# A change to a kernel

A Trainium2 kernel in raw Bass. Each change is traced through the code before it is run; then its result is given, and at the end why.

## The inputs

The reference program's inputs, by name, type and shape:

~~~text
x: float32 [3125, 64]
src: int32 [100000]
dst: int32 [100000]
edge_attr_128: float32 [100000, 128]
edge_attr_64: float32 [100000, 64]
edge_type_32: int32 [100000]
L0_gnn_relation_weight: float32 [32, 64, 64]
L0_gnn_res_w1: float32 [64, 64]
L0_gnn_res_w2: float32 [64, 64]
L2_gnn_W_f: float32 [256, 64]
L2_gnn_b_f: float32 [64]
L2_gnn_W_s: float32 [256, 64]
L2_gnn_b_s: float32 [64]
L3_gnn_W1l: float32 [64, 320]
L3_gnn_b1l: float32 [320]
L3_gnn_W1r: float32 [64, 320]
L3_gnn_b1r: float32 [320]
L3_gnn_att1: float32 [5, 64]
L3_gnn_bias1: float32 [64]
L3_gnn_W2l: float32 [64, 320]
L3_gnn_b2l: float32 [320]
L3_gnn_W2r: float32 [64, 320]
L3_gnn_b2r: float32 [320]
L3_gnn_att2: float32 [5, 64]
L3_gnn_bias2: float32 [64]
L3_gnn_Wfc: float32 [64, 64]
L3_gnn_bfc: float32 [64]
~~~

## The kernel

This version passes the check below. Parts that the changes do not touch are left out, as marked.

~~~python
from contextlib import ExitStack, contextmanager
import concourse.bass as bass
from concourse import mybir
P = 128
N, D = 3125, 64
E = 100000
R = 32
H = 5
HD = H * D
DE = 128
NB = N // 125
NR = P * NB
# ... lines 13 to 17 left out
K = 28
NCH = J // K
CE = 128
CH = EP // CE
# ... lines 22 to 25 left out
NT = 57
S = NT * TS
SP = 95
SQ = S // SP
assert S >= CH + N // WD + 1 and SP * SQ == S and NB % WD == 0
EG = 4
CW = P * EG
NC = EP // CW
WN = NB
NWIN = N // WN
WC = WN * H
LP, LQ = 108, 3
LS = LP * LQ
U = 6
FP = 16
assert LS >= NC + NWIN + 1 and LS % (2 * U) == 0 and NC % 2 == 0
WR = 42
# ... lines 43 to 45 left out
KC = 12
# ... lines 47 to 50 left out
CR, CQ = 112, J // 112
PN, BP = 4, 8
NP = 1568
assert NP >= J + N // PN + 1 and NP % (BP * NCH) == 0 and NP % CR == 0 and PN * R == P
assert CR * CQ == J and NK * KC == JX and NK % 2 == 0 and 3 * WR <= P and XC >= NWR and XC <= CR
# ... lines 56 to 61 left out
class Chain:
    def __init__(self, eng, sem):
        self.eng, self.sem, self.n, self.turn = eng, sem, 0, None
    def count(self):
        return self.n if self.turn is None else self.turn + self.n
# ... lines 67 to 70 left out
    def wait(self, at=None):
        self.eng.wait_ge(self.sem, self.count() if at is None else at)
# ... lines 73 to 75 left out
    def begin(self, i, each):
        self.before, self.each, self.turn = self.n, each, i * each
    def end(self, turns):
        assert self.n - self.before == self.each, (self.n - self.before, self.each)
        self.n = self.before + self.each * turns
        self.turn = None
class Space:
# ... lines 83 to 87 left out
    def ps(self, name, shape, dt=f32):
        return self.ctx.enter_context(self.nc.psum_tensor(self.own(name), shape, dt))
# ... lines 90 to 110 left out
def setup(nc, g, a):
# ... lines 112 to 122 left out
    with phase(nc) as s:
# ... lines 124 to 129 left out
        psR = s.ps("psR", [P, 2, 256])
        loaded = s.sem("loaded")
        cleared = s.sem("cleared")
        made = s.sem("made")
# ... lines 134 to 200 left out
def gather_columns(pool, table, width, index, stage, buf, c, i, k, done, staged):
    c.link(pool.tensor_copy(stage[:, k, :], index[:, bass.ds((i * 2 + k) * K, K)]))
    pool.sem_inc(staged, 1)
    for j in range(K):
        pool.indirect_dma_start(buf[:, k, j, 0:width] if width == buf.shape[3] else buf[:, k, j, D:2 * D], None,
                                table, bass.IndirectOffsetOnAxis(stage[:, k, j:j + 1], 0)).then_inc(done[k], 16)
def first_tables(nc, g, a):
    g.hpST, g.same = g.pairs.sb("hpST", [P, J], i32), g.pairs.sb("same", [P, NP])
    g.pair_rel, g.pair_base = g.pairs.sb("pair_rel", [1, NP], i32), g.pairs.sb("pair_base", [1, NP // BP], i32)
    g.last_pair = g.pairs.sb("last_pair", [1, J], i32)
    g.colsT, g.iotaB = g.hot.sb("colsT", [P, 2, S], bf16), g.hot.sb("iotaB", [P, P], bf16)
    PT = NP // CR
    with phase(nc) as t:
# ... lines 214 to 216 left out
        psT, psH = t.ps("psT", [D, 2, 512]), t.ps("psH", [P, 2, 1024])
# ... lines 218 to 224 left out
        last, last_i = t.sb("last", [CR, CQ]), t.sb("last_i", [CR, CQ], i32)
        upto, pair_i, pair = t.sb("upto", [CR, J]), t.sb("pair_i", [CR, PT + 1], i32), t.sb("pair", [CR, PT + 1])
        column, same = t.sb("column", [CR, PT + 1]), t.sb("same_p", [CR, PT])
# ... lines 228 to 237 left out
        win, begin = t.sb("win", [P, CH]), t.sb("begin", [P, CH])
# ... lines 239 to 241 left out
        before = t.sb("before", [P, max(SQ, PT) + 1, CH], bf16)
# ... lines 243 to 246 left out
        psX = t.ps("psX", [P, 2, 512])
        loaded, made, dve, cols, wide, spread, cols_turned, taken, rows_in, grouped, group_out = (
            t.sem(n) for n in ("loaded", "made", "dve", "cols", "wide", "spread", "cols_turned", "taken", "rows_in",
                               "grouped", "group_out"))
        got_rows, got_keys = t.pool_sem(g, 0), t.pool_sem(g, 1)
        chunks_of = lambda ap: ap.rearrange("(p q e) -> p q e", p=CR, e=CE)
        with nc.Block() as block:
            @block.sync
            def _(sp):
# ... lines 256 to 271 left out
                sp.dma_start(g.pair_same.rearrange("(p t) -> p t", p=CR), same[:, :]).then_inc(place_out, 16)
                sp.dma_start(g.pair_group.rearrange("(p t) -> p t", p=CR), pgroup_i[:, :]).then_inc(place_out, 16)
                sp.wait_ge(place_out, 32)
                sp.dma_start(g.same[:, :], g.pair_same.partition_broadcast(P)).then_inc(place_in, 16)
                sp.dma_start(g.pair_rel[:, :], g.pair_group.rearrange("(o n) -> o n", o=1)).then_inc(place_in, 16)
# ... lines 277 to 310 left out
            def _(pe):
                for b in range(NB):
# ... lines 313 to 317 left out
                    for h in range(2):
                        if b >= 1:
                            pe.wait_ge(half_out[h], b)
                        for q in range(2):
                            end = pe.matmul(psH[:, h, q * 512:(q + 1) * 512], xT[:, b % 2, :],
                                            w[:, (2 * h + q) * 512:(2 * h + q + 1) * 512], start=True, stop=True)
                        end.then_inc(half_made[h], 1)
                    if b == 1:
                        pe.wait_ge(wide, 1)
                        for q in range(7):
                            at = (q % 4) * (CH // 7)
                            end = pe.matmul(psX[:, q // 4, at:at + CH // 7], ones[0:CH // 7, :], diag[:, q, :],
                                            start=True, stop=True)
                        end.then_inc(spread, 1)
                pe.wait_ge(hidden, 1)
                pe.wait_ge(cols, 1)
                for q in range(CQ):
                    end = pe.transpose(psX[:, q // 4, (q % 4) * CR:(q % 4 + 1) * CR], hps[:, q, :], g.ident[0:CR, 0:CR])
                end.then_inc(turned, 1)
# ... lines 337 to 374 left out
            def _(v):
# ... lines 376 to 382 left out
                c.mark(v.tensor_copy(begin[:, :], chunk_i[:, :, :].rearrange("p q c -> p (q c)")))
# ... lines 384 to 404 left out
                c.link(v.tensor_tensor(begin[:, :], begin[:, :], win[:, :], ALU.add))
                def chunks(out, bounds, at, rows, n):
                    c.link(v.tensor_tensor(before[0:rows, 0:n, :], bounds[0:rows, :].unsqueeze(1).to_broadcast([rows, n, CH]),
                                           at[:, :].unsqueeze(2).to_broadcast([rows, n, CH]), ALU.is_le))
                    c.link(v.tensor_reduce(out[:, :], before[0:rows, 0:n, :], X, ALU.add))
                    c.link(v.tensor_scalar(out[:, :], out[:, :], -1.0, None, ALU.add))
                chunks(chG, begin, stepG, SP, SQ)
# ... lines 412 to 415 left out
                c.link(v.tensor_tensor(before[0:CR, 0:PT + 1, :], upto[:, :].unsqueeze(1).to_broadcast([CR, PT + 1, J]),
                                       pair[:, :].unsqueeze(2).to_broadcast([CR, PT + 1, J]), ALU.is_lt))
                c.link(v.tensor_reduce(column[:, :], before[0:CR, 0:PT + 1, :], X, ALU.add))
                c.link(v.tensor_scalar(column[:, :], column[:, :], float(J - 1), None, ALU.min))
                c.mark(v.tensor_copy(column_i[:, :], column[:, 1:PT + 1]))
                c.mark(v.tensor_tensor(same[:, :], column[:, 1:PT + 1], column[:, 0:PT], ALU.is_equal))
# ... lines 422 to 424 left out
                chunks(chR, begin, stepR, SP, SQ + 1)
# ... lines 426 to 446 left out
                c.link(v.tensor_copy(g.pair_base[:, :], g.pair_rel[:, 0:NP:BP]))
                rel = g.pair_rel[:, :].rearrange("o (b i) -> o b i", i=BP)
                c.mark(v.tensor_tensor(rel, rel, g.pair_base[:, :].unsqueeze(2).to_broadcast([1, NP // BP, BP]), ALU.subtract))
# ... lines 450 to 454 left out
                for q in range(CQ):
                    c.mark(v.tensor_copy(g.hpST[:, q:J:CQ], psX[:, q // 4, (q % 4) * CR:(q % 4 + 1) * CR]))
                c.wait()
                v.sem_inc(hidden_out, 1)
                for q in range(SQ):
                    v.wait_ge(cols_turned, q + 1)
                    v.tensor_copy(g.colsT[:, 0, q * SP:(q + 1) * SP], psX[:, q % 2, 0:SP])
                    v.tensor_copy(g.colsT[:, 1, q * SP:(q + 1) * SP], psX[:, q % 2, P:P + SP]).then_inc(taken, 1)
                v.wait_ge(taken, SQ)
# ... lines 464 to 470 stand in the diff
        self.hot = s.sb("hot", [P, 2, 2 * TS, P], bf16)
        self.tile = s.sb("tile", [P, 2, NB, TC], bf16)
        self.ps, self.iota = s.ps("psA", [P, self.RING, 512]), s.ps("ps_iota", [P, P])
        self.hot_made, self.hot_used, self.stored = (
            [s.sem(f"{n}{k}") for k in range(2)] for n in ("hot_made", "hot_used", "tile_stored"))
        self.counted, self.moved = s.sem("counted"), s.sem("moved")
    def one_hots(self, c, v, tile, k, turn):
        v.wait_ge(self.hot_used[k], turn + 1)
        at = bass.ds(tile * TS, TS) if not isinstance(tile, int) else slice(tile * TS, (tile + 1) * TS)
        c.link(v.tensor_copy(self.cols[:, k], self.g.colsT[:, :, at]))
        v.tensor_tensor(self.hot[:, k], self.cols[:, k].rearrange("p n s -> p (n s)").unsqueeze(2).to_broadcast([P, 2 * TS, P]),
                        self.iota[:, :].unsqueeze(1).to_broadcast([P, 2 * TS, P]), ALU.is_equal).then_inc(self.hot_made[k], 1)
# ... lines 483 to 487 left out
    def products(self, pe, before, r, n, turn):
        NG, GS, k = self.NG, self.GS, r % 2
        if n == 0:
            pe.wait_ge(self.hot_made[k], turn + 1)
        pe.wait_ge(self.moved, before * NG + n + 1)
        for j in range(min(GS, TS - n * GS)):
            st = n * GS + j
            last = pe.matmul(self.ps[:, (r * NG + n) % self.RING, j * TC:(j + 1) * TC], self.hot[:, k, st, :],
                             self.hot[:, k, TS + st, 0:TC], start=True, stop=True)
        last.then_inc(self.counted, 1)
        if n == NG - 1:
            pe.wait_ge(self.counted, before * NG + NG)
            pe.sem_inc(self.hot_used[k], 1)
    def act_begin(self, act):
        act.sem_inc(self.moved, self.RING)
        for k in range(2):
            act.sem_inc(self.stored[k], 16)
    def move(self, act, before, r, n, turn):
# ... lines 506 to 508 left out
        act.wait_ge(self.counted, before * self.NG + n + 1)
        act.activation(self.tile[:, k, :, n * self.GS * WD:(n * self.GS + m) * WD],
                       self.ps[:, (r * self.NG + n) % self.RING, 0:m * TC].rearrange("p (s a) -> p a s", a=NB),
                       ACT.Copy).then_inc(self.moved, 1)
    def store(self, sp, before, k):
        sp.wait_ge(self.moved, before * self.NG + (self.NG + self.RING))
        at = bass.ds(before * P, P) if not isinstance(before, int) else slice(before * P, (before + 1) * P)
        sp.dma_start(self.g.adj[at, :], self.tile[:, k].rearrange("p a c -> p (a c)")).then_inc(self.stored[k], 16)
    def sp_end(self, sp):
        sp.wait_ge(self.stored[0], ((NT + 1) // 2 + 1) * 16)
        sp.wait_ge(self.stored[1], (NT // 2 + 1) * 16)
def relation_rows(nc, g, a):
    M = NP // BP // NCH
# ... lines 522 to 535 stand in the diff
        dve_c, copied, staged, numbered, laned, told = (
            s.sem(n) for n in ("dve_c", "copied", "staged", "numbered", "laned", "told"))
        paired, neared, hot_ready, chained = (s.sem(n) for n in ("paired", "neared", "hot_ready", "chained"))
        tiles = Tiles(nc, g, s)
        batch = lambda i, n: i * (2 * M) + n
        blocks = g.hpx[0:NR * R, :].rearrange("(n r) c -> r n c", r=PN * R)
        with nc.Block() as block:
            @block.sync
            def _(sp):
                for k in range(2):
                    sp.sem_inc(run_out[k], 16)
                def load_locs(x, k):
# ... lines 548 to 554 stand in the diff
                        x = i * 2 + k
                        base = nc.values_load_multi_w_load_instructions(
                            g.pair_base[0:1, bass.ds(x * M, M)], engines=[mybir.EngineType.SP], min_val=0, max_val=NR // PN - BP,
                            skip_runtime_bounds_check_because="bounded where the table is made")[1]
                        for m in range(M):
                            n = k * M + m
                            sp.wait_ge(paired, batch(i, n) + 1)
                            sp.dma_start(window[:, n % 2], blocks[:, bass.ds(base[m], BP), 0:D]).then_inc(window_in[n % 2], 16)
                            if m == 2:
                                if not (last and k == 1):
                                    sp.wait_ge(hot_ready, x * M + 1)
                                    load_locs(x + 1, 1 - k)
                                if not (first and k == 0):
                                    tiles.store(sp, i * TB + (2 * k - 1), 1)
                            if m == 4 and not (first and k == 0):
                                store_runs(x - 1, 1 - k)
                            if m == 6:
                                tiles.store(sp, i * TB + 2 * k, 0)
                load_locs(0, 0)
                turn(0, True, False)
                with sp.Fori(1, LAST) as i:
                    turn(i, False, False)
                turn(LAST, False, True)
                tiles.store(sp, NT - 2, 1)
                store_runs(NCH - 1, 1)
                tiles.store(sp, NT - 1, 0)
                tiles.sp_end(sp)
                for k in range(2):
                    sp.wait_ge(run_out[k], (NCH // 2 + 1) * 16)
            @block.gpsimd
            def _(pool):
                c = Chain(pool, copied)
                pool.iota(lane_i[:, :], pattern=[[1, 1]], base=0, channel_multiplier=-1).then_inc(numbered, 1)
                with pool.Fori(0, NCH // 2) as i:
                    c.begin(i, 2)
                    for k in range(2):
                        pool.wait_ge(t_out[k], i * 16 + 16)
                        pool.wait_ge(x_out[k], i * 16 + 16)
                        gather_columns(pool, g.hpx, 2 * D, g.hpST, stage, rows, c, i, k, got, staged)
                c.end(NCH // 2)
            @block.tensor
# ... lines 596 to 618 stand in the diff
            def _(act):
                for k in range(2):
                    act.sem_inc(t_out[k], 16)
                    act.sem_inc(x_out[k], 16)
                tiles.act_begin(act)
                act.wait_ge(laned, 1)
                def pair_hots(i, n):
                    k, m = divmod(n, M)
                    if m == 0:
                        act.wait_ge(locs_in[k], i * 16 + 16)
                    act.wait_ge(paired, batch(i, n) + 1)
                    act.activation(near[:, n % 2, :], locs[:, k, m * W:(m + 1) * W], ACT.Abs, bias=lane[:, 0:1]).then_inc(neared, 1)
                    act.wait_ge(neared, batch(i, n) + 1)
                    act.activation(hot[:, n % 2, :], near[:, n % 2, :], ACT.Relu, bias=1.0, scale=-1.0).then_inc(hot_ready, 1)
                def turn(i, last):
                    for n in range(2 * M):
                        k, m = divmod(n, M)
                        if n + 1 < 2 * M:
# ... lines 637 to 639 left out
                        for at in (2 * m, 2 * m + 1):
                            r, part = 2 * k + at // Tiles.NG, at % Tiles.NG
                            tiles.move(act, i * TB + r, r, part, i * (TB // 2) + r // 2)
                        if m == M - 1:
# ... lines 644 to 649 left out
                pair_hots(0, 0)
                with act.Fori(0, LAST) as i:
                    turn(i, False)
                turn(LAST, True)
                for part in range(Tiles.NG):
                    tiles.move(act, NT - 1, 0, part, NT // 2)
                for k in range(2):
                    act.wait_ge(t_out[k], (NCH // 2 + 1) * 16)
                    act.wait_ge(x_out[k], (NCH // 2 + 1) * 16)
# ... lines 659 to 671 stand in the diff
                        v.wait_ge(told, i * 2 + k + 1)
                        v.wait_ge(run_out[k], i * 16 + 16)
# ... lines 674 to 697 stand in the diff
    with phase(nc) as s:
        dst_z, ef, t = (s.sb(n, [P, B, K, D]) for n in ("dst_z", "ef", "t_z"))
        sc, sj, rows = s.sb("sc", [P, B, K]), s.sb("sj", [P, J]), s.sb("score_r", [CR, CQ, CE])
        psS = s.ps("psS", [P, 2, 512])
        hotP, hotB = s.sb("hotP", [P, 2, K, P], bf16), s.sb("hotB", [P, 2, K, NB], bf16)
        cols, w = s.sb("cols", [P, 2, 2, K], bf16), s.sb("w", [P, 10, NB])
        dstF, dstP, dstB = s.sb("dstF", [P, J]), s.sb("dstP", [P, J]), s.sb("dstB", [P, J])
        iotaI, iotaB = s.sb("iotaI", [P, P], i32), s.sb("iotaB", [P, P], bf16)
        nodeI, nodeF = s.sb("nodeI", [P, NB], i32), s.sb("nodeF", [P, NB])
        ones, lower, zero = s.sb("ones", [P, P]), s.sb("lower", [P, P]), s.sb("zero", [P, P], bf16)
        psC, psE = s.ps("psC", [P, 512]), s.ps("psE", [P, 512])
        hot, counted = ([s.sem(f"{n}{k}") for k in range(2)] for n in ("hot", "counted"))
        made, dve, degrees, total, before, sq, sqd = (
            s.sem(n) for n in ("made", "dve", "degrees", "total", "before", "sq", "sqd"))
# ... lines 712 to 715 left out
        def load_dst(eng, engine, x, k, lo):
            at = nc.values_load_multi_w_load_instructions(
                g.last_pair[0:1, bass.ds(x * K + lo, HK)], engines=[engine], min_val=0, max_val=NP - 1,
                skip_runtime_bounds_check_because="bounded where the table is made")[1]
# ... lines 720 to 722 left out
        with nc.Block() as block:
            @block.sync
            def _(sp):
                with sp.Fori(0, TURNS) as i:
                    for k in range(B):
# ... lines 728 to 732 left out
                        load_dst(sp, mybir.EngineType.SP, x, k, 0)
# ... lines 734 to 749 left out
            def _(act):
                for k in range(B):
                    load_dst(act, mybir.EngineType.Activation, k, k, HK)
                def turn(i, last):
                    for k in range(B):
# ... lines 755 to 757 left out
                        if not last:
                            load_dst(act, mybir.EngineType.Activation, x + B, k, HK)
                with act.Fori(0, TURNS - 1) as i:
# ... lines 761 to 765 left out
            def _(v):
# ... lines 767 to 776 left out
                def count(i, k):
# ... lines 778 to 781 left out
                    v.tensor_tensor(hotP[:, h], cols[:, h, 0, :].unsqueeze(2).to_broadcast([P, K, P]),
                                    iotaB[:, :].unsqueeze(1).to_broadcast([P, K, P]), ALU.is_equal).then_inc(hot[h], 1)
                    v.tensor_tensor(hotB[:, h], cols[:, h, 1, :].unsqueeze(2).to_broadcast([P, K, NB]),
                                    iotaB[:, 0:NB].unsqueeze(1).to_broadcast([P, K, NB]), ALU.is_equal).then_inc(hot[h], 1)
# ... lines 786 to 808 left out
                with v.Fori(0, TURNS - 1) as i:
                    c.begin(i, 2 * B)
# ... lines 811 to 814 left out
                c.end(TURNS - 1)
                turn(TURNS - 1, True)
                for h in range(2):
                    v.wait_ge(turned, h + 1)
                    lo, hi = (0, 4) if h == 0 else (4, CQ)
                    end = v.tensor_copy(rows[:, lo:hi, :], psS[0:CR, h, 0:(hi - lo) * CE].rearrange("r (q e) -> r q e", e=CE))
                end.then_inc(moved, 1)
                deg, cum, tot, start, has = (w[:, n, :] for n in range(5))
                t1, q, cross, end, t2 = (w[:, n, :] for n in range(5, 10))
# ... lines 824 to 833 left out
                v.wait_ge(before, 1)
                c.link(v.tensor_copy(tot[:, 1:2], psE[:, 0:1]))
                c.link(v.tensor_scalar(end, cum, tot[:, 1:2], -1.0, ALU.add, ALU.add))
                c.mark(v.tensor_scalar(g.nothas[:, :], has, -1.0, 1.0, ALU.mult, ALU.add))
                c.link(v.scalar_tensor_tensor(start, deg, -1.0, end, ALU.mult, ALU.add))
                c.link(v.tensor_scalar(start, start, 1.0, None, ALU.add))
                c.link(v.tensor_scalar(q, end, 1.0 / J, -(0.5 - 0.5 / J), ALU.mult, ALU.add))
# ... lines 841 to 845 left out
                c.link(v.tensor_scalar(t2, end, -float(EP), None, ALU.add))
# ... lines 847 to 858 left out
            def _(pe):
# ... lines 860 to 863 left out
                with pe.Fori(0, NCH // 2) as i:
                    for h in range(2):
                        pe.wait_ge(hot[h], i * 2 + 2)
# ... lines 867 to 872 left out
                pe.wait_ge(scored, NCH)
                for q in range(CQ):
                    end = pe.transpose(psS[0:CR, q // 4, (q % 4) * CE:(q % 4 + 1) * CE], sj[:, q * CR:(q + 1) * CR], g.ident[:, :])
                    if q in (3, CQ - 1):
                        end.then_inc(turned, 1)
                pe.wait_ge(made, 5)
                pe.wait_ge(total, 1)
                pe.matmul(psE[:, 0:1], lower[:, :], w[:, 2, 0:1], start=True, stop=True).then_inc(before, 1)
def carry_over(nc, g, s, heads, first, last, out, combine):
# ... lines 882 to 885 left out
    ps = s.ps("ps_carry", [P, 2, P])
    pt = s.ps("ps_carried", [P, 2, D])
    ready, turned, scanned, back, chain = (s.sem(f"carry_{n}") for n in ("ready", "turned", "scanned", "back", "chain"))
    with nc.Block() as block:
        @block.vector
        def _(v):
# ... lines 892 to 901 left out
            v.tensor_tensor_scan(left[0:heads, 1:P + 1], flag[0:heads, 0, :], ps[0:heads, 0, :], neutral, op, combine)
            v.tensor_tensor_scan(right[0:heads, 0:P][:, ::-1], flag[0:heads, 1, ::-1], ps[0:heads, 1, ::-1], neutral,
# ... lines 904 to 907 left out
        def _(pe):
            pe.transpose(ps[0:heads, 0, :], last, g.ident[:, :])
            pe.transpose(ps[0:heads, 1, :], first, g.ident[:, :]).then_inc(turned, 1)
# ... lines 911 to 913 left out
def softmax(nc, g, heads, selfs=None):
    for stage, combine in (("max", ALU.max), ("sum", ALU.add)):
        with phase(nc) as s:
# ... lines 917 to 939 left out
            with nc.Block() as block:
                @block.vector
                def _(v):
                    c = Chain(v, chain)
                    c.n = (3 if stage == "max" else 0) + 5 * heads
                    if stage == "max":
# ... lines 946 to 949 left out
                        if selfs is not None:
# ... lines 951 to 954 left out
                    else:
# ... lines 956 to 959 left out
                        if selfs is not None:
# ... lines 961 to 963 left out
                        if selfs is not None:
                            c.mark(v.tensor_tensor(selfs, selfs, total[:, :, :], ALU.mult))
                        c.link(v.tensor_tensor(g.score[:, 0:heads, :], g.score[:, 0:heads, :], total[:, :, :], ALU.mult))
                if stage == "max":
                    @block.scalar
                    def _(act):
                        act.wait_ge(shifted, 1)
                        if selfs is not None:
                            act.activation(selfs, selfs, ACT.Exp).then_inc(exped, 1)
                        act.activation(g.score[:, 0:heads, :], g.score[:, 0:heads, :], ACT.Exp).then_inc(exped, 1)
def scan_columns(v, out, data, prev, cont, first, last):
    for f in range(first, last):
        end = v.tensor_tensor_scan(out[:, :, f], cont, data[:, :, f], prev[:, f:f + 1], ALU.mult, ALU.add)
    return end
class Sums:
    def __init__(self, g, s, queue_sems):
        self.g = g
        self.msg, self.sums = (s.sb(n, [P, 2, D, K]) for n in ("msg", "sums"))
        self.flags = s.ps("flags", [P, 512])
# ... lines 983 to 1014 left out
    def store_all(self, eng):
        for k in range(2):
            eng.sem_inc(self.free[k], 1)
        with eng.Fori(0, NCH // 2) as i:
# ... lines 1019 to 1022 left out
def weighted_sums(nc, g):
    with phase(nc) as s:
        rows, ws = s.sb("rows", [P, 2, K, D]), s.sb("ws", [P, 2, K])
        sums = Sums(g, s, [s.pool_sem(g, k) for k in range(2)])
        flags = s.ps("flags_w", [P, 2, 512])
# ... lines 1028 to 1030 left out
        with nc.Block() as block:
            @block.sync
            def _(sp):
                with sp.Fori(0, NCH // 2) as i:
# ... lines 1035 to 1040 left out
            def _(v):
# ... lines 1042 to 1069 left out
                before = c.n
                with v.Fori(0, NCH // 2 - 1) as i:
                    c.begin(i, 8)
                    c.turn = i * 8 + before
                    c.n = 0
                    turn(i, False)
                    c.n += before
                c.end(NCH // 2 - 1)
                turn(NCH // 2 - 1, True)
                sums.dve_end(c, v)
            @block.scalar
            def _(act):
# ... lines 1082 to 1102 left out
                with act.Fori(0, NCH // 2 - 1) as i:
                    turn(i, False)
                turn(NCH // 2 - 1, True)
# ... lines 1106 to 1110 left out
class NodeSums:
    def __init__(self, nc, g, s, out):
        self.g, self.out = g, out
        self.part, self.carried = s.sb("part", [P, NB, D]), s.sb("carried", [P, 2, D])
# ... lines 1115 to 1122 left out
    def carries(self, pool):
        pool.wait_ge(self.kept, 16)
        for b in range(NB):
            pool.indirect_dma_start(self.part[:, b, :], None, self.g.carry,
                                    bass.IndirectOffsetOnAxis(self.g.idxCar[:, b:b + 1], 0)).then_inc(self.got_c, 16)
    def add(self, v):
        v.wait_ge(self.got_e, 16 * NB)
        v.wait_ge(self.got_c, 16 * NB)
        v.tensor_tensor(self.out[:, :, :], self.out[:, :, :], self.part[:, :, :], ALU.add).then_inc(self.chain, 1)
# ... lines 1132 to 1150 left out
def sums_and_tables(nc, g, a, out):
    with phase(nc) as s:
        sums = NodeSums(nc, g, s, out)
        ps1, ps5 = s.ps("ps1", [P, 512]), s.ps("ps5", [P, 5, 512])
# ... lines 1155 to 1182 left out
def node_linear(nc, g, srcs, weights, out):
    with phase(nc) as s:
        S, nout = len(srcs), out.shape[3]
        kin = srcs[0].shape[2]
        xT = s.sb("xT", [kin, 2, S, P])
        psT = s.ps("psT", [kin, 2, 512])
        psZ = s.ps("psZ", [P, 2, 512])
        turned, ready, made, evac = (s.sem(n) for n in ("turned", "ready", "made", "evac"))
# ... lines 1191 to 1218 left out
def layernorm(v, c, data, tmp, stat, var_ready, std_ready, at=1):
# ... lines 1220 to 1229 left out
def root(act, stat, var_ready, std_ready, at=1):
    act.wait_ge(var_ready, at)
    act.activation(stat[:, 2, :], stat[:, 1, :], ACT.Sqrt).then_inc(std_ready, 1)
def relation_output(nc, g, a, nbh):
    with phase(nc) as s:
# ... lines 1235 to 1238 left out
        ps = s.ps("psw", [D, 2, D])
        loaded, turned, chain, var_ready, std_ready = (s.sem(n) for n in ("loaded", "wturned", "chain", "var", "std"))
        with nc.Block() as block:
# ... lines 1242 to 1246 left out
            def _(pe):
                pe.wait_ge(loaded, 32)
                for n in range(2):
                    last = pe.transpose(ps[:, n, :], wr[:, n, :], g.ident[0:D, 0:D])
                last.then_inc(turned, 1)
            @block.vector
            def _(v):
# ... lines 1254 to 1257 left out
                c.link(v.tensor_copy(wT[:, :, :], ps[:, :, :]))
# ... lines 1259 to 1273 left out
class StepJoins:
    def __init__(self, g, t, joins, dinv2):
        self.g, self.joins, self.dinv2 = g, joins, dinv2
        self.group, self.own = t.sb("group_b", [TC, NT, TS]), t.sb("group_own", [TC, NT])
        self.diff_i, self.row_i = t.sb("diff_i", [TC, TC], i32), t.sb("row_i", [TC, 1], i32)
        self.diff, self.fifth, self.row = t.sb("diff", [TC, TC]), t.sb("fifth", [TC, TC]), t.sb("row_f", [TC, 1])
        self.later, self.last = t.sb("later", [TC, TC]), t.sb("last", [TC, TC])
        self.mine, self.equal, self.cross = t.sb("mine", [TC, TS]), t.sb("equal", [TC, NT, TS]), t.sb("cross", [TC, NT, TS])
        self.loaded, self.made, self.dve = t.sem("groups_in"), t.sem("joins_made"), t.sem("joins_dve")
# ... lines 1283 to 1288 left out
    def vector(self, v):
        group, own, diff, fifth, row = self.group, self.own, self.diff, self.fifth, self.row
        later, last, mine, equal, cross = self.later, self.last, self.mine, self.equal, self.cross
# ... lines 1292 to 1304 left out
        c.link(v.tensor_tensor(equal[:, :, :], group[:, :, :], mine[:, :].unsqueeze(1).to_broadcast([TC, NT, TS]), ALU.mult))
        c.link(v.tensor_reduce(own[:, :], equal[:, :, :], X, ALU.add))
        c.mark(v.tensor_tensor(equal[:, :, :], group[:, :, :], own[:, :].unsqueeze(2).to_broadcast([TC, NT, TS]), ALU.is_equal))
        c.mark(v.memset(cross[:, 0, :], 0.0))
        c.link(v.tensor_tensor(cross[:, 1:NT, :], group[:, 1:NT, :],
                               own[:, 0:NT - 1].unsqueeze(2).to_broadcast([TC, NT - 1, TS]), ALU.is_equal))
        for a in range(WD):
            for n, flags, mask in ((0, equal, later), (1, cross, last)):
                c.mark(v.tensor_tensor(self.joins[:, :, n, a:TC:WD], flags[:, :, :],
                                       mask[:, a:TC:WD].unsqueeze(1).to_broadcast([TC, NT, TS]), ALU.mult))
        c.wait()
def propagate(nc, g, y, joins, scale, final):
    B = 3
    with phase(nc) as s:
# ... lines 1319 to 1321 left out
        psY, psR = s.ps("psY", [P, B, 512]), s.ps("psR", [P, B, 512])
# ... lines 1323 to 1327 left out
        with nc.Block() as block:
            @block.sync
            def _(sp):
                with sp.Fori(0, NT // B) as i:
# ... lines 1332 to 1336 left out
            def _(pe):
# ... lines 1338 to 1359 left out
                with pe.Fori(1, NT // B) as i:
# ... lines 1361 to 1366 left out
                join(NT // B - 1, 2)
            @block.vector
            def _(v):
# ... lines 1370 to 1382 left out
                with v.Fori(0, NT // B) as i:
# ... lines 1384 to 1392 left out
            def _(act):
# ... lines 1394 to 1399 left out
                with act.Fori(0, NT // B) as i:
# ... lines 1401 to 1409 left out
            def _(pool):
                for k in range(B):
                    pool.wait_ge(stored[k], (NT // B + 1) * 16)
# ... lines 1413 to 1417 left out
def add_norm(nc, g, terms, first=None):
    with phase(nc) as s:
        tmp, stat = s.sb("tmp", [P, NB, D]), s.sb("stat", [P, 3, NB])
        chain, var_ready, std_ready = s.sem("chain"), s.sem("var"), s.sem("std")
        with nc.Block() as block:
            @block.vector
            def _(v):
                c = Chain(v, chain)
                if first is not None:
# ... lines 1427 to 1433 left out
def put_nodes(nc, g, h):
    with phase(nc) as s:
        put, sent, got = s.sem("put"), s.pool_sem(g, 0), s.pool_sem(g, 1)
        with nc.Block() as block:
            @block.sync
            def _(sp):
                sp.dma_start(g.table.rearrange("(p b) d -> p b d", b=NB), h[:, :, :]).then_inc(put, 16)
            @block.gpsimd
            def _(pool):
# ... lines 1443 to 1446 left out
                pool.indirect_dma_start(g.row_start[:, :], None, g.table,
# ... lines 1448 to 1472 left out
def gated_convolution(nc, g, a):
    G = 4
    NG = K // G
    SPR = 4
    with phase(nc) as s:
# ... lines 1478 to 1491 left out
        both = s.sb("both", [P, 2, K, 2 * D])
# ... lines 1493 to 1496 left out
        gate, core = s.sb("gate", [P, 4, G, D]), s.ps("core", [P, 2, G, D])
        sums = Sums(g, s, [s.sem(f"stored{k}") for k in range(2)])
        cont_row = sums.flags[:, FP * K:FP * K + K]
        psB, psZ = s.ps("psB", [P, 2, G, P]), s.ps("psZ", [P, 4, G, P])
# ... lines 1501 to 1504 left out
        turned, both_out, made, logs, low, sig, chained, multiplied = (
            s.sem(n) for n in ("turned", "both_out", "made", "logs", "low", "sig", "chained", "multiplied"))
        grp = lambda i, k, n: i * (2 * NG) + (k * NG + n + 1)
        ahead = 2 * NG
        with nc.Block() as block:
            @block.sync
            def _(sp):
# ... lines 1512 to 1536 left out
                with sp.Fori(0, NCH // 2 - 1) as i:
                    turn(i, False)
                turn(NCH // 2 - 1, True)
            @block.gpsimd
            def _(pool):
                c = Chain(pool, pool_c)
                with pool.Fori(0, NCH // 2) as i:
                    c.begin(i, 2)
                    for k in range(2):
                        pool.wait_ge(turned, grp(i, k, NG - 1))
                        gather_columns(pool, g.table, D, g.srcI, stage, both, c, i, k, got, staged)
                c.end(NCH // 2)
            @block.tensor
            def _(pe):
# ... lines 1551 to 1553 left out
                with pe.Fori(0, NCH // 2) as i:
                    for n in range(2 * NG + 1):
                        if n < 2 * NG:
                            k, m = divmod(n, NG)
# ... lines 1558 to 1564 left out
                        if n >= 1:
                            q = n - 1
                            k, m = divmod(q, NG)
# ... lines 1568 to 1581 left out
            def _(act):
# ... lines 1583 to 1587 left out
                def turn(i, first):
                    for n in range(2 * NG + 2):
# ... lines 1590 to 1600 left out
                        if 1 <= n <= 2 * NG:
# ... lines 1602 to 1605 left out
                            act.activation(la[:, q % 4], psZ[:, q % 4], ACT.Abs).then_inc(chained, 1)
                            act.wait_ge(chained, i * (4 * NG) + 2 * q + 1)
                            act.activation(la[:, q % 4], la[:, q % 4], ACT.Exp, scale=-1.0).then_inc(chained, 1)
                            act.wait_ge(chained, i * (4 * NG) + 2 * q + 2)
# ... lines 1610 to 1615 left out
                with act.Fori(1, NCH // 2) as i:
                    turn(i, False)
                sums.turn(act, NCH // 2 - 1, 1)
                sums.store(act, NCH // 2 - 1, 1)
                act.wait_ge(sums.stored[1], (NCH // 2 + 1) * 16)
            @block.vector
            def _(v):
# ... lines 1623 to 1628 left out
                def spread_starts(i, k, part, parts):
                    if part == 0:
# ... lines 1631 to 1633 left out
                    end = scan_columns(v, both[:, k], starts[:, k], both[:, 1 - k, K - 1, 0:D], cont_row,
                                       D * part // parts, D * (part + 1) // parts)
# ... lines 1636 to 1667 left out
                before = c.n
# ... lines 1669 to 1712 left out
def window_steps(g, a, t, psW, psT):
    first_i, first = t.sb("wfirst_i", [NC // 2, 2], i32), t.sb("wfirst", [NC // 2, 2])
    ones, iotaI = t.sb("wones", [P, P]), t.sb("wiotaI", [P, WN], i32)
    diag, begin = t.sb("wdiag", [NC // 2, 2, NC // 2]), t.sb("wbegin", [P, NC])
    chunk_i, step_i = t.sb("wchunk_i", [P, 2, NC // 2], i32), t.sb("wstep_i", [LP, LQ], i32)
    before = t.sb("wbefore", [LP, LQ, NC], bf16)
    step, ch, chI = t.sb("wstep", [LP, LQ]), t.sb("wch", [LP, LQ]), t.sb("wchI", [LP, 2, LQ], i32)
    raw, loc = t.sb("wraw", [LP, LQ, CW], i32), t.sb("wloc", [LP, LQ, CW])
    loaded, made, dve, spread, wide, chosen, rows_in, ready, turned, kept, back = (
        t.sem(n) for n in ("loaded", "made", "dve", "spread", "wide", "chosen", "rows_in", "ready", "turned", "kept", "back"))
# ... lines 1723 to 1795 left out
def edge_tables(g, a, t, psP, psT):
# ... lines 1797 to 1805 left out
    part = t.sb("epart", [P, 1])
# ... lines 1807 to 1811 left out
    made, dve, src_in, dst_in, summed, totals = (t.sem(n) for n in ("made", "dve", "src_in", "dst_in", "summed", "totals"))
# ... lines 1813 to 1848 left out
    def tensor(pe):
        pe.wait_ge(made, 4)
        pe.wait_ge(totals, 1)
        pe.matmul(psP[0:CR, 0:1], lower[:, :], tot[:, :], start=True, stop=True).then_inc(summed, 1)
# ... lines 1853 to 1926 left out
def gat_edges(nc, g, h, selfs):
    G = 2
    NG = KC // G
    XK = (NB + 3) // 2
    with phase(nc) as s:
# ... lines 1932 to 1934 left out
        locs, hot = s.sb("locs", [3 * WR, 2, KC * CE], bf16), s.sb("hot_t", [3 * WR, 2, KC * CE], bf16)
# ... lines 1936 to 1944 left out
        hot_made, made, added, prod, scored, neared = (s.sem(n) for n in ("hot_made", "made", "added", "prod", "scored", "neared"))
# ... lines 1946 to 1950 left out
        pick = lambda at: nc.values_load_multi_w_load_instructions(
            g.firsts[0:1, bass.ds(at, KC)], engines=[mybir.EngineType.PE], min_val=0, max_val=NWR - 1,
            skip_runtime_bounds_check_because="clamped where the table is made")[1]
        node3 = g.xr3.rearrange("(p b q) c -> p b (q c)", b=NB, q=3)
        whole = NR // WR
        with nc.Block() as block:
# ... lines 1957 to 2045 left out
            def _(act):
# ... lines 2047 to 2064 left out
                with act.Fori(0, NK // 2) as i:
                    for k in range(2):
# ... lines 2067 to 2071 left out
                        act.activation(hot[:, k, :], near[:, :], ACT.Relu, bias=1.0, scale=-1.0).then_inc(hot_made, 1)
            @block.vector
            def _(v):
# ... lines 2075 to 2116 left out
                before = c.n
# ... lines 2118 to 2227 left out
def gat_sums(nc, g, acc, peak):
    with phase(nc) as s:
        xs, aw = s.sb("xs", [P, 2, U, EG, 80]), s.sb("aw", [P, 2, U, EG * H])
        hot, A = s.sb("hotw", [P, 2, U * EG, WN], bf16), s.sb("A", [P, 2, U * EG, WC])
        ps = s.ps("ps_steps", [P, 2, 2, 512])
# ... lines 2233 to 2238 left out
        pick = lambda engine, n, at: nc.values_load_multi_w_load_instructions(
            g.steps[0:1, n, bass.ds(at, U)], engines=[engine], min_val=0, max_val=NC - 1 if n == 0 else NWIN * WC,
            skip_runtime_bounds_check_because="clamped where the table is made")[1]
        with nc.Block() as block:
# ... lines 2243 to 2285 left out
            def _(v):
# ... lines 2287 to 2316 left out
                before = c.n
# ... lines 2318 to 2331 left out
def gat_output(nc, g, acc, peak, selfs, out):
    with phase(nc) as s:
        den, w = s.sb("den", [P, NB, H]), s.sb("w_node", [P, 4, NB, H])
        prod, part = s.sb("prod", [P, 2, 2, HD]), s.sb("part", [P, NB, D])
        xl = s.sb("xl", [P, NB, ZH])
        xl_in = [s.sem(f"xl_in{n}") for n in range(NB // 5)]
        ps = s.ps("ps_out", [P, 4, 512])
        turned, cleared, chain, ready, exped, made, weighed = (
            s.sem(n) for n in ("den_in", "cleared", "chain", "ready", "exped", "made", "weighed"))
# ... lines 2341 to 2424 left out
    g.table = scratch("table", (NR, D))
# ... lines 2426 to 2535 left out
~~~

## The check

Each version is built for the chip and then run in the instruction-level simulator with its race detector on. The run must end, and the outputs must be finite and agree with the reference within bounds. A version can fail by a data race, a semaphore race, a deadlock, NaN or inf, wrong values, a read of memory that it has not written, or a refusal by the build. The simulator fills memory that was never written with NaN and refuses most reads of bytes that still belong to an earlier tile.

## Change 1, to the kernel above

~~~diff
--- before.py
+++ after.py
@@ -464,7 +464,7 @@
 class Tiles:
     GS = 4
     NG = (TS + GS - 1) // GS
-    RING = 4
+    RING = 2
     def __init__(self, nc, g, s):
         self.nc, self.g = nc, g
         self.cols = s.sb("cols", [P, 2, 2, TS], bf16)
@@ -522,14 +522,15 @@
     PC, W = M * BP, BP * CE
     LAST = NCH // 2 - 1
     TB = 4
-    assert M * BP * NCH == NP and 2 * Tiles.NG == 2 * M and TB * (NCH // 2) == NT - 1
+    AHEAD = 4
+    assert 4 * M % AHEAD == 0 and NCH % 4 == 0 and M * BP * NCH == NP and 2 * Tiles.NG == 2 * M and TB * (NCH // 2) == NT - 1
     with phase(nc) as s:
         stage, rows = s.sb("stage_i", [P, 2, K], i32), s.sb("rows_s", [P, 2, K, 2 * D])
         locs, near = s.sb("pair_loc", [P, 2, PC * CE], bf16), s.sb("near", [P, 2, W], bf16)
         hot, window = s.sb("pair_hot", [P, 2, W]), s.sb("window", [P, 2, BP, D])
         run, same = s.sb("pair_run", [P, 2, PC, D]), s.sb("same_c", [P, 2, PC])
         lane_i, lane = s.sb("lane_i", [P, 1], i32), s.sb("lane", [P, 1])
-        psP = s.ps("psP", [P, 2, BP * D])
+        psP = s.ps("psP", [P, AHEAD, BP * D])
         got = [s.pool_sem(g, k) for k in range(2)]
         two = lambda name: [s.sem(f"{name}{k}") for k in range(2)]
         locs_in, window_in, run_out, t_out, x_out = (two(n) for n in ("locs_in", "window_in", "run_out", "t_out", "x_out"))
@@ -548,7 +549,7 @@
                     sp.dma_start(locs[:, k, :], g.pair_locs.rearrange("p e -> (p e)")[bass.ds(x * (PC * CE), PC * CE)].partition_broadcast(P)
                                  ).then_inc(locs_in[k], 16)
                 def store_runs(x, k):
-                    sp.wait_ge(chained, x * PC + (PC + 17))
+                    sp.wait_ge(chained, x * PC + (PC + AHEAD * BP + 1))
                     sp.dma_start(g.dst_runs[:, bass.ds(x * PC, PC), :], run[:, k]).then_inc(run_out[k], 16)
                 def turn(i, first, last):
                     for k in range(2):
@@ -596,23 +597,25 @@
             def _(pe):
                 tiles.pe_begin(pe)
                 pe.sem_inc(paired, 2)
-                with pe.Fori(0, NCH // 2) as i:
-                    for n in range(2 * M):
-                        k, m = divmod(n, M)
-                        rel = nc.values_load_multi_w_load_instructions(
-                            g.pair_rel[0:1, bass.ds(batch(i, n) * BP, BP)], engines=[mybir.EngineType.PE], min_val=0, max_val=BP - 1,
-                            skip_runtime_bounds_check_because="bounded where the table is made")[1]
-                        pe.wait_ge(window_in[n % 2], i * (16 * M) + (n // 2 + 1) * 16)
-                        pe.wait_ge(hot_ready, batch(i, n) + 1)
-                        pe.wait_ge(chained, batch(i, n) * BP + 9)
-                        for j in range(BP):
-                            last = pe.matmul(psP[:, n % 2, j * D:(j + 1) * D], hot[:, n % 2, j * CE:(j + 1) * CE],
-                                             window[:, n % 2, bass.ds(rel[j], 1), :].rearrange("p o c -> p (o c)"),
-                                             start=True, stop=True)
-                        last.then_inc(paired, 1)
-                        for at in (2 * m, 2 * m + 1):
-                            r, part = 2 * k + at // Tiles.NG, at % Tiles.NG
-                            tiles.products(pe, i * TB + r, r, part, i * (TB // 2) + r // 2)
+                with pe.Fori(0, NCH // 4) as two_turns:
+                    for u in range(2):
+                        i = two_turns * 2 + u
+                        for n in range(2 * M):
+                            k, m = divmod(n, M)
+                            rel = nc.values_load_multi_w_load_instructions(
+                                g.pair_rel[0:1, bass.ds(batch(i, n) * BP, BP)], engines=[mybir.EngineType.PE], min_val=0, max_val=BP - 1,
+                                skip_runtime_bounds_check_because="bounded where the table is made")[1]
+                            pe.wait_ge(window_in[n % 2], i * (16 * M) + (n // 2 + 1) * 16)
+                            pe.wait_ge(hot_ready, batch(i, n) + 1)
+                            pe.wait_ge(chained, batch(i, n) * BP + 9)
+                            for j in range(BP):
+                                last = pe.matmul(psP[:, (u * 2 * M + n) % AHEAD, j * D:(j + 1) * D], hot[:, n % 2, j * CE:(j + 1) * CE],
+                                                 window[:, n % 2, bass.ds(rel[j], 1), :].rearrange("p o c -> p (o c)"),
+                                                 start=True, stop=True)
+                            last.then_inc(paired, 1)
+                            for at in (2 * m, 2 * m + 1):
+                                r, part = 2 * k + at // Tiles.NG, at % Tiles.NG
+                                tiles.products(pe, i * TB + r, r, part, i * (TB // 2) + r // 2)
                 for part in range(Tiles.NG):
                     tiles.products(pe, NT - 1, 0, part, NT // 2)
             @block.scalar
@@ -659,13 +662,13 @@
             @block.vector
             def _(v):
                 c = Chain(v, dve_c)
-                v.sem_inc(chained, 16)
+                v.sem_inc(chained, AHEAD * BP)
                 v.wait_ge(numbered, 1)
                 v.tensor_copy(lane[:, :], lane_i[:, :]).then_inc(laned, 1)
                 v.memset(run[:, 1, PC - 1, :], 0.0).then_inc(chained, 1)
                 tiles.dve_begin(c, v)
                 tiles.one_hots(c, v, 0, 0, 0)
-                def runs(i, n):
+                def runs(i, n, u):
                     k, m = divmod(n, M)
                     if m == 0:
                         v.tensor_copy(same[:, k, :], g.same[:, bass.ds((i * 2 + k) * PC, PC)]).then_inc(told, 1)
@@ -674,24 +677,26 @@
                     v.wait_ge(paired, batch(i, n) + 3)
                     for j in range(BP):
                         at = m * BP + j
-                        v.wait_ge(chained, batch(i, n) * BP + (j + 17))
+                        v.wait_ge(chained, batch(i, n) * BP + (AHEAD * BP + 1 + j))
                         v.scalar_tensor_tensor(run[:, k, at, :], run[:, k, at - 1, :] if at else run[:, 1 - k, PC - 1, :],
-                                               same[:, k, at:at + 1], psP[:, n % 2, j * D:(j + 1) * D], ALU.mult,
+                                               same[:, k, at:at + 1], psP[:, (u * 2 * M + n) % AHEAD, j * D:(j + 1) * D], ALU.mult,
                                                ALU.add).then_inc(chained, 1)
                 before = c.n
-                with v.Fori(0, NCH // 2) as i:
-                    c.begin(i, TB)
-                    c.turn = i * TB + before
-                    c.n = 0
-                    for n in range(2 * M):
-                        k, m = divmod(n, M)
-                        runs(i, n)
-                        if m == 1:
-                            tiles.one_hots(c, v, i * TB + (2 * k + 1), 1, i * (TB // 2) + k)
-                        if m == 5:
-                            tiles.one_hots(c, v, i * TB + (2 * k + 2), 0, i * (TB // 2) + (k + 1))
-                    c.n += before
-                c.end(NCH // 2)
+                with v.Fori(0, NCH // 4) as two_turns:
+                    c.begin(two_turns, 2 * TB)
+                    for u in range(2):
+                        i = two_turns * 2 + u
+                        c.turn = i * TB + before
+                        c.n = 0
+                        for n in range(2 * M):
+                            k, m = divmod(n, M)
+                            runs(i, n, u)
+                            if m == 1:
+                                tiles.one_hots(c, v, i * TB + (2 * k + 1), 1, i * (TB // 2) + k)
+                            if m == 5:
+                                tiles.one_hots(c, v, i * TB + (2 * k + 2), 0, i * (TB // 2) + (k + 1))
+                    c.n = before + 2 * TB
+                c.end(NCH // 4)
 def relation_scores(nc, g):
     B, HK = 4, K // 2
     TURNS = NCH // B
~~~

### Trace

1. The hunks in order.
 - `RING` goes 4 to 2: banks of `psA`, thresholds on `moved`.
 - `AHEAD = 4` and a longer assert.
 - `psP` goes from `[P, 2, BP * D]` to `[P, AHEAD, BP * D]`.
 - `store_runs` threshold: `+ 17` becomes `AHEAD * BP + 1`, added to PC.
 - PE loop: `Fori(0, NCH // 4)` with two unrolled turns, `psP` index `(u * 2 * M + n) % AHEAD`.
 - DVE: the seed of `chained` becomes `AHEAD * BP`; `runs` takes `u`, waits for `AHEAD * BP + 1 + j`, and reads the new bank; the loop is unrolled by two with new Chain bookkeeping.

2. Constants. `CR * CQ == J` with CR = 112, and the two-part transpose of 4 plus the rest, fit CQ = 7 and J = 784, so NCH = 784 / 28 = 28. Then M = 1568 / 8 / 28 = 7, PC = 56, LAST = 13. `2 * Tiles.NG == 2 * M` gives NG = 7. The new assert has 28 % 4 = 0 twice, 7 * 8 * 28 = 1568, and 4 * 14 = 56 = NT - 1. It holds.

3. PSUM space. `psP` was 2 * 512 fp32 = 4 KiB per partition and becomes 8 KiB. `psA` `[P, RING, 512]` was 8 KiB and becomes 4 KiB. `ps_iota` is 512 bytes. The sizes still add up to 12.5 KiB of data, and each 512-column row is one 2 KiB bank. With `psP` allocated before `psA`, both still start on bank boundaries and `ps_iota` starts at the same 12 KiB. Each matmul writes 64 or at most 125 fp32 columns inside one bank. This closes.

4. Can PE overwrite a `psA` bank that ACT still reads? Number the products g = before * 7 + n. PE waits `moved >= g + 1`, and ACT seeds `self.RING` = 2. Product 0 needs 1 and product 1 needs 2, both met by the seed. Product 2 needs 3, which is move 0 done, and its bank is 0. Product 27 needs 28, so moves 0 to 25 are done, and bank 1 was last used by 25. The bank index restarts with r each turn, but 28 % 2 = 0, so it equals g % 2. The tail has g = 392, r = 0, bank 0, again even. The moves read the same expression after `counted >= g + 1`. While ACT reads one bank PE can write only the other, so the PSUM collision rule of the Trainium skill's PSUM page, which applies per bank and quadrant, is not met.

5. Do the stores follow the seed? `store` waits `before * NG + (NG + self.RING)`: for tile 0 that is 9 = 2 + 7 moves, exact. For tile 56 it is 401 = 2 + 399. This closes because the line names RING.

6. Can PE overwrite a `psP` bank that DVE still reads? Let b = batch(i, n) = 14i + n. The index for u and n is (14u + n) % 4; one loop body has 28 batches, 28 % 4 = 0, so it equals b % 4. That also covers the crossing from n = 13 (13 % 4 = 1) to u = 1, n = 0 (14 % 4 = 2).
 `chained` starts with 32 and the memset adds 1. PE waits `b * 8 + 9`. For b = 0, 1, 2 that is 9, 17, 25, met by the seed. For b = 3 it is 33, after the memset. For b = 4 it is 41 = 33 + 8, so all eight steps of batch 0 have completed, whose bank is 0. For b = 200 it is 1609 = 33 + 1576, batches 0 to 196. The last, b = 391, needs 3137 = 33 + 8 * 388, batches 0 to 387, and its bank 3 was last used by 387. The unchanged constant 9 is thus exact for four banks.

7. DVE side. `runs` waits `paired >= b + 3`; the seed is 2, so batch b has been written. Step j waits `8b + 33 + j`, the full count before it: 33 for the first, 40 for the last of batch 0. Each step reads the previous `run` row, so this completion wait is required on VectorE, and it remains. The bank expression matches the PE one with the same u. The combined instruction has one PSUM tensor input.

8. `store_runs` for x = 0 waits 56 + 33 = 89 = 33 + 56 steps, and for x = 27 it waits 1512 + 89 = 1601. But step 6 ran b to 391, while 14 turns of 14 batches give only b up to 195. Correction: the middle trip is b = 100, needing 809 = 33 + 8 * 97, batches 0 to 96; the last is b = 195, needing 1569 = 33 + 8 * 192, batches 0 to 191, bank 3 last used by 191. The final `chained` is 33 + 1568 = 1601, equal to the last store's threshold.

9. PE may now be four batches ahead of DVE. Did the tighter wait protect `hot` or `window`? `pair_hots` waits `paired >= b + 1`, so batches to b - 2 are complete before `hot[:, n % 2]` is rewritten. SP waits for the same before the window DMA. Both depend on PE completion, not on DVE. `n % 2` keeps b's parity since 14 is even. `run` is guarded by `run_out`, which DVE waits for at m == 0, and `same` is written and read on DVE behind `told` and the chain.

10. Loop counts. PE trips 0 to 6 with `i = two_turns * 2 + u` cover i = 0 to 13 once each. `window_in` needs i * 112 + (n // 2 + 1) * 16: at i = 1, n = 0 that is 128, after seven loads of slot 0 in turn 0. SP still issues in turns of i, so the order agrees. `products` gets the same before, r and turn values as formerly.

11. Chain bookkeeping. `begin(two_turns, 8)` stores self.before. Each u sets `c.turn = i * 4 + before` and `c.n = 0`, and the four `one_hots` links bring it to 4. So u = 1 starts at 4 beyond u = 0, and the next trip at 8. Afterwards `c.n = before + 8` satisfies `end`'s assert, and 8 * 7 = 56 equals the old 4 * 14. Link's body is left out; only `count()` is needed here, and it gives consecutive values.

12. Deadlock from the shorter ring? PE at batch b, product 2b + 1, needs move 2b - 1, which ACT makes in its step b - 1. That step needs products up to 2b - 1, already issued, and the stored tile. At m = 3 the odd tile starts and needs the store that SP issues at m = 2, which awaits moves of the preceding block. The even tile needs the m = 6 store, which awaits moves ending at m = 3. ACT makes `pair_hots` of b + 1 from `paired` up to batch b - 1 before its moves. SP's m = 4 `store_runs` awaits DVE's finished previous block, whose PE batches are past; DVE's `one_hots` at m = 1 and m = 5 wait for tiles PE ends at the preceding m = 6 and at m = 3. No cycle appears.

13. Semaphore races: `chained` is raised only by DVE and `moved` only by ACT, in serial order, and the larger seeds precede the counted increments.

14. Weighing. The riskiest new access is PE's write of `psP` bank b % 4; `pe.wait_ge(chained, batch(i, n) * BP + 9)` with seed 32 closes it. The hidden lines (`pe_begin`, `dve_begin`, part of `move`) could hold a literal for the ring, and the PE body holds twice as many loaded register values, but nothing printed fails. The forecast is a pass.

Verdict before the run: it passes the check (chance of passing: 88 in 100).

### Result

The version passed the check. It also gave the right result on a Trainium2 chip.

## Why change 1 passed

A near version failed with a data race:

~~~text
PsumBankConflict: PSUM bank conflict (core 0): PE WRITE(psP) and the earlier DVE READ(psP) both use PSUM bank 0, partitions 0-31, and nothing orders them: the earlier instruction is DVE instruction #227 and engine PE is only synchronized with DVE instructions through #211.
[cut]
~~~

From that version to this one (the hunks that bear on the fault; one other is left out):

~~~diff
--- before.py
+++ after.py
@@ -523,5 +523,6 @@
     LAST = NCH // 2 - 1
     TB = 4
-    assert M * BP * NCH == NP and 2 * Tiles.NG == 2 * M and TB * (NCH // 2) == NT - 1
+    AHEAD = 4
+    assert 4 * M % AHEAD == 0 and NCH % 4 == 0 and M * BP * NCH == NP and 2 * Tiles.NG == 2 * M and TB * (NCH // 2) == NT - 1
     with phase(nc) as s:
         stage, rows = s.sb("stage_i", [P, 2, K], i32), s.sb("rows_s", [P, 2, K, 2 * D])
@@ -598,21 +598,23 @@
                 tiles.pe_begin(pe)
                 pe.sem_inc(paired, 2)
-                with pe.Fori(0, NCH // 2) as i:
-                    for n in range(2 * M):
-                        k, m = divmod(n, M)
-                        rel = nc.values_load_multi_w_load_instructions(
-                            g.pair_rel[0:1, bass.ds(batch(i, n) * BP, BP)], engines=[mybir.EngineType.PE], min_val=0, max_val=BP - 1,
-                            skip_runtime_bounds_check_because="bounded where the table is made")[1]
-                        pe.wait_ge(window_in[n % 2], i * (16 * M) + (n // 2 + 1) * 16)
-                        pe.wait_ge(hot_ready, batch(i, n) + 1)
-                        pe.wait_ge(chained, batch(i, n) * BP + 9)
-                        for j in range(BP):
-                            last = pe.matmul(psP[:, n % AHEAD, j * D:(j + 1) * D], hot[:, n % 2, j * CE:(j + 1) * CE],
-                                             window[:, n % 2, bass.ds(rel[j], 1), :].rearrange("p o c -> p (o c)"),
-                                             start=True, stop=True)
-                        last.then_inc(paired, 1)
-                        for at in (2 * m, 2 * m + 1):
-                            r, part = 2 * k + at // Tiles.NG, at % Tiles.NG
-                            tiles.products(pe, i * TB + r, r, part, i * (TB // 2) + r // 2)
+                with pe.Fori(0, NCH // 4) as two_turns:
+                    for u in range(2):
+                        i = two_turns * 2 + u
+                        for n in range(2 * M):
+                            k, m = divmod(n, M)
+                            rel = nc.values_load_multi_w_load_instructions(
+                                g.pair_rel[0:1, bass.ds(batch(i, n) * BP, BP)], engines=[mybir.EngineType.PE], min_val=0, max_val=BP - 1,
+                                skip_runtime_bounds_check_because="bounded where the table is made")[1]
+                            pe.wait_ge(window_in[n % 2], i * (16 * M) + (n // 2 + 1) * 16)
+                            pe.wait_ge(hot_ready, batch(i, n) + 1)
+                            pe.wait_ge(chained, batch(i, n) * BP + 9)
+                            for j in range(BP):
+                                last = pe.matmul(psP[:, (u * 2 * M + n) % AHEAD, j * D:(j + 1) * D], hot[:, n % 2, j * CE:(j + 1) * CE],
+                                                 window[:, n % 2, bass.ds(rel[j], 1), :].rearrange("p o c -> p (o c)"),
+                                                 start=True, stop=True)
+                            last.then_inc(paired, 1)
+                            for at in (2 * m, 2 * m + 1):
+                                r, part = 2 * k + at // Tiles.NG, at % Tiles.NG
+                                tiles.products(pe, i * TB + r, r, part, i * (TB // 2) + r // 2)
                 for part in range(Tiles.NG):
                     tiles.products(pe, NT - 1, 0, part, NT // 2)
@@ -667,5 +669,5 @@
                 tiles.dve_begin(c, v)
                 tiles.one_hots(c, v, 0, 0, 0)
-                def runs(i, n):
+                def runs(i, n, u):
                     k, m = divmod(n, M)
                     if m == 0:
@@ -678,20 +680,22 @@
                         v.wait_ge(chained, batch(i, n) * BP + (AHEAD * BP + 1 + j))
                         v.scalar_tensor_tensor(run[:, k, at, :], run[:, k, at - 1, :] if at else run[:, 1 - k, PC - 1, :],
-                                               same[:, k, at:at + 1], psP[:, n % AHEAD, j * D:(j + 1) * D], ALU.mult,
+                                               same[:, k, at:at + 1], psP[:, (u * 2 * M + n) % AHEAD, j * D:(j + 1) * D], ALU.mult,
                                                ALU.add).then_inc(chained, 1)
                 before = c.n
-                with v.Fori(0, NCH // 2) as i:
-                    c.begin(i, TB)
-                    c.turn = i * TB + before
-                    c.n = 0
-                    for n in range(2 * M):
-                        k, m = divmod(n, M)
-                        runs(i, n)
-                        if m == 1:
-                            tiles.one_hots(c, v, i * TB + (2 * k + 1), 1, i * (TB // 2) + k)
-                        if m == 5:
-                            tiles.one_hots(c, v, i * TB + (2 * k + 2), 0, i * (TB // 2) + (k + 1))
-                    c.n += before
-                c.end(NCH // 2)
+                with v.Fori(0, NCH // 4) as two_turns:
+                    c.begin(two_turns, 2 * TB)
+                    for u in range(2):
+                        i = two_turns * 2 + u
+                        c.turn = i * TB + before
+                        c.n = 0
+                        for n in range(2 * M):
+                            k, m = divmod(n, M)
+                            runs(i, n, u)
+                            if m == 1:
+                                tiles.one_hots(c, v, i * TB + (2 * k + 1), 1, i * (TB // 2) + k)
+                            if m == 5:
+                                tiles.one_hots(c, v, i * TB + (2 * k + 2), 0, i * (TB // 2) + (k + 1))
+                    c.n = before + 2 * TB
+                c.end(NCH // 4)
 def relation_scores(nc, g):
     B, HK = 4, K // 2
~~~

The riskiest place is the turn boundary. A turn has 14 batches, and 14 % 4 = 2, while PE's wait `chained >= batch(i, n) * BP + 9` assumes that batch b reuses the bank of batch b - 4.

With a seed of 32 plus the memset's 1, batch 14 needs 121 = 33 + 88, so batches 0 to 10 are read. Here `(u * 2 * M + n) % AHEAD` gives batch 14 bank 2, last used by batch 10. Two turns make 28 batches, 28 % 4 = 0, so the index stays b % 4 in every trip; `assert 4 * M % AHEAD == 0` guards that.

The near version used `n % AHEAD` in a one-turn loop. Batch 14 went back to bank 0, which batch 12 had used, under the same wait. The message names PE WRITE(psP), an earlier DVE READ(psP) and bank 0. PE is ordered only through #211 and the read is #227; the gap of 16 is likely the eight steps of batch 11 and the eight of batch 12.

The rule comes from the message and the PSUM page: two engines on one bank and quadrant must be ordered. The wait count comes from the code.

`psA` passes a similar test: 28 products per turn is even, and the seed of `moved` and the wait in `store` name `RING`.

The trace in hindsight. Step 6 decided it: it took the index across n = 13 and u = 1, and matched `b * 8 + 9` to batch b - 4. Step 6 is false in "The last, b = 391, needs 3137"; the last batch is 195, needing 1569, and the "b = 200" trip does not exist either. Step 8 corrected the last batch. The other printed counts recompute. Step 13 speaks of "the larger seeds", but only the seed of `chained` grew, from 16 to 32; the seed of `moved` is `self.RING` and fell from 4 to 2.

Step 2 took CQ = 7 partly from a guess; the asserts alone give NCH = 28 and M = 7. Steps 4, 11 and 12 lean on left-out lines: `pe_begin`, `link`, part of `move` and ACT's call of `pair_hots`. The pass settles step 14's doubts about a literal ring size and PE register values for this build.

To carry over. When a ring of PSUM banks is deepened inside a loop whose bank index restarts each trip, and the wait assumes that batch b reuses the bank of batch b minus the depth, check that the batches per loop body divide by the new depth, and at the first batch of the second trip compare the bank's last reader with the batch that the wait really covers.
